# Masked cross-attention followed by a gated feed-forward block with quantised weights

A Trainium2 kernel in raw Bass, and a series of changes to it. Each change is traced through the code, then its result is given.

The kernel writes one instruction stream per engine and orders them only with semaphores. In the attention phase `pipeline` runs 16 batches through four overlapped steps: context load and split, K and V projection, row maxima, then exponentials and the product with V, with operands kept as float16 high and low halves. In the feed-forward phase the 1600 tokens are taken in chunks of 512, 512, 512 and 64; `hidden` loops over 16 hidden blocks while PE, ScalarE, VectorE and Pool hand over `psW`, `sil`, `h32`, `sqb` and `acc`. The banks of `psO` are shared by the transposes, the output projection, the sums of squares and the down projection. Counted increments such as `y_done`, `proj_ps` and `zl_done` decide when each bank may be read or written again.

## The inputs

The reference program's inputs, by name, type and shape:

~~~text
x: float32 [16, 100, 512]
ctx_2048: float32 [16, 361, 512]
mask_BxS2_bf1: bool [16, 361]
L0_xattn_Wq: float32 [512, 512]
L0_xattn_Wk: float32 [512, 128]
L0_xattn_Wv: float32 [512, 128]
L0_xattn_Wo: float32 [512, 512]
L0_ffn_w_gate_up: float32 [4096, 512]
L0_ffn_w_proj: float32 [512, 2048]
~~~

## The kernel

This version passes the check below. Parts that the changes do not touch are left out, as marked.

~~~python
from contextlib import ExitStack
import concourse.bass as bass
import numpy as np
from concourse import mybir
F32 = mybir.dt.float32
F16 = mybir.dt.float16
BF16 = mybir.dt.bfloat16
U8 = mybir.dt.uint8
ALU = mybir.AluOpType
ACT = mybir.ActivationFunctionType
AX = mybir.AxisListType
P = 128
B, SQ, D = 16, 100, 512
SK = 361
G, HPG, DH = 4, 4, 32
NH = G * HPG
HID = 2048
TOK = B * SQ
KC = D // P
KT = -(-SK // P)
SKP = KT * P
NM = HID // P
CH = 512
CHUNKS = [min(CH, TOK - c * CH) for c in range(-(-TOK // CH))]
TILES = [[min(P, n - i * P) for i in range(-(-n // P))] for n in CHUNKS]
UNIT = 1024
NU_GU, NU = NM, NM + NM * D // UNIT
NC = len(CHUNKS)
NT = sum(len(t) for t in TILES)
FIRST = [sum(len(t) for t in TILES[:c]) for c in range(NC)]
SEGMENTS = [[(0, 8, 2)], [(0, 3, 18), (3, 8, None)], [(0, 8, None)], [(0, 8, None)]]
WS = 64.0
ZS = 256.0
LN_EPS = 1e-5
RMS_EPS = float(np.finfo(np.float32).eps)
PSHIFT = float(10 * np.log(2))
SCORE_SCALE = 1.0 / float(np.sqrt(DH))
SCALE_MIN = 9.9837779998779297e-09
MASK_Q, MASK_K = 2048.0, 65504.0
ROW_AUX, ROW_MAX = 96, 126
def count(per, pair, parity, extra):
    return pair * (2 * per) + (per * parity + extra)
def xattn_ffn(nc, x, ctxT, mask, wq, wk, wv, wo, w_gu, w_p, qaux, kaux, kpos, ident_h,
              block_h, ones_h, out):
    with ExitStack() as ctx:
        def sb(name, shape, dt):
            return ctx.enter_context(nc.sbuf_tensor(name, shape, dt))
        def sem(name):
            return ctx.enter_context(nc.semaphore(name))
        q_dram = nc.dram_tensor("q_dram", (2, HPG, P, TOK), F16, kind="Internal").ap()
        k_dram = nc.dram_tensor("k_dram", (2, 2, P, SKP), F16, kind="Internal").ap()
        kvar_dram = nc.dram_tensor("kvar_dram", (B, 3, SKP), F16, kind="Internal").ap()
        any_dram = nc.dram_tensor("any_dram", (B, 1), F32, kind="Internal").ap()
        ident = sb("ident", [P, P], F32)
        block64 = sb("block64", [P, P], F16)
        onesf = sb("onesf", [P, P], F32)
        key_ones = sb("key_ones", [P, 2, DH], F16)
        flag = sb("flag", [P, B], F32)
        minus_half = sb("minus_half", [P, 1], F32)
        oT = sb("oT", [P, 2, HPG, TOK], F16)
        wo_s = sb("wo_s", [P, 2, KC, D], F16)
        xs = sb("xs", [P, 2, 4, D], F32)
        zT = sb("zT", [P, 2, KC, CH], F16)
        zrow = sb("zrow", [P, 2, D], F32)
        stats = sb("stats", [P, 2, 6], F32)
        mv = sb("mv", [P, 2, 2], F32)
        ve = sb("ve", [P, 2, 1], F32)
        rstd = sb("rstd", [P, 2, 1], F32)
        def carve(name, words):
            tile, at = sb(name, [P, words], F32), [0]
            def part(n):
                at[0] += n
                assert at[0] <= words
                return tile[:, at[0] - n:at[0]]
            return tile, part, at
        one, part, _ = carve("one", 2 * NM * CH)
        p32 = part(KT * G * 400).rearrange("p (t g c) -> p t g c", t=KT, g=G)
        ph = part(KT * G * 200).bitcast(F16).rearrange("p (t g c) -> p t g c", t=KT, g=G)
        pl = part(KT * G * 200).bitcast(F16).rearrange("p (t g c) -> p t g c", t=KT, g=G)
        ctx32 = part(2 * KC * SKP).rearrange("p (b k s) -> p b k s", b=2, k=KC)
        ctxs = part(2 * KC * SKP).bitcast(F16).rearrange("p (b h k s) -> p b h k s", b=2, h=2, k=KC)
        h32 = one[:, 0:NM * CH].rearrange("p (m n) -> p m n", m=NM)
        hn = one[:, NM * CH:2 * NM * CH].bitcast(F16).rearrange("p (h m n) -> p h m n", h=2, m=NM)
        w32 = [one[:, 0:2048].rearrange("p (k n) -> p k n", k=KC),
               one[:, 2048:2560].rearrange("p (k n) -> p k n", k=KC),
# ... lines 86 to 88 left out
        maskb = one[0:B, 5504:5504 + SK]
        kvar = one[0:B, 5888:5888 + 3 * SKP // 2].bitcast(F16).rearrange("p (r s) -> p r s", r=3)
        kposs = one[0:B, 6528:6528 + SKP // 2].bitcast(F16)
        mask8 = one[0:B, 6784:6784 + 96].bitcast(U8)[:, 0:SK]
        two, part, _ = carve("two", NU * UNIT // 2)
        w_ffn = two[:, :].bitcast(BF16).rearrange("p (u n) -> p u n", u=NU)
        wq_s = part(KC * D).bitcast(F16).rearrange("p (h k n) -> p h k n", h=2, k=KC)
        wkv_s = part(KC * 2 * P).bitcast(F16).rearrange("p (h v k n) -> p h v k n", h=2, v=2, k=KC)
        kst = part(G * SKP).bitcast(F16).rearrange("p (b g s) -> p b g s", b=2, g=G)
        qst = part(NH * SQ).bitcast(F16).rearrange("p (b n q) -> p b n q", b=2, n=NH)
        vs = part(2 * KT * P).bitcast(F16).rearrange("p (b h t n) -> p b h t n", b=2, h=2, t=KT)
        qstage = part(HPG * CH).bitcast(F16).rearrange("p (h a n) -> p h a n", h=2, a=HPG)
        kh_s = part(SKP).bitcast(F16).rearrange("p (h s) -> p h s", h=2)
        rsum = part(400)
        o32 = part(400)
        wraw = sb("wraw", [P, 2, UNIT], F32)
        wtmp = sb("wtmp", [P, 4, UNIT], BF16)
        wb, wa2, wsg, wsc = (wtmp[:, i, :] for i in range(4))
        mx = sb("mx", [P, NH], F32)
        mc = sb("mc", [NH, SQ], F32)
        mrow = sb("mrow", [NH, 2, SQ], F16)
# ... lines 110 to 114 left out
        psW = ctx.enter_context(nc.psum_tensor("psW", [P, 2, 2, 512], F32))
        psB = ctx.enter_context(nc.psum_tensor("psB", [P, 2, 512], F32))
        psO = ctx.enter_context(nc.psum_tensor("psO", [P, 2, 512], F32))
# ... lines 118 to 148 left out
        def tile_list(c):
            return [(FIRST[c] + i, i, n) for i, n in enumerate(TILES[c])]
        def x_loads(rnd, c, i):
            before = sum(1 for r in range(2) for cc in range(NC) if (r, cc) < (rnd, c)
                         and cc % 2 == c % 2 and i < len(TILES[cc]))
            return 16 * (before + 1)
        def pipeline(fori, step):
            for j in (-2, -1, 0, 1):
                step(*(known(j + d) for d in range(4)))
            with fori(1, B // 2 - 2) as pair:
                for parity in range(2):
                    step(*((pair + (parity + d) // 2, (parity + d) % 2, 2) for d in range(4)))
            for j in range(B - 4, B):
                step(*(known(j + d) for d in range(4)))
        def known(b):
            return (b // 2, b % 2, b) if 0 <= b < B else None
        def hidden(fori, c, body):
            for lo, hi, unit in SEGMENTS[c]:
                if lo == 0 and c == 0:
                    body(0, None if unit is None else unit, True)
                    lo = 1
                with fori(lo, hi) as i:
                    body(2 * i, None if unit is None else unit + 2 * i, False)
        block = ctx.enter_context(nc.Block())
        @block.sync
        def _(sp):
            def wait(*waits):
                waits = [(s, v if isinstance(v, int) else sp.snap(sp.to_reg(v))) for s, v in waits]
                for s, v in waits:
                    sp.wait_ge(s, v)
            def load_x(rnd, c):
                for T, i, n in tile_list(c):
                    sl = (c % 2) * 4 + i
                    if rnd == 0 and c >= 2:
                        sp.wait_ge(z_done, FIRST[c - 2] + i + 1)
                    if rnd == 1 and c < 2:
                        sp.wait_ge(z_done, NT)
# ... lines 186 to 194 left out
            for b in range(2):
                sp.dma_start(kst[ROW_AUX:P, b, :, :], kaux).then_inc(const_ld, 16)
                sp.dma_start(qst[ROW_AUX:P, b, :, :], qaux).then_inc(const_ld, 16)
            sp.dma_start(block64[:, :], block_h).then_inc(const_ld, 16)
            sp.dma_start(key_ones[:, :, :], ones_h).then_inc(const_ld, 16)
            sp.wait_ge(any_done, 2)
# ... lines 201 to 210 left out
            def load_ctx(st):
                pair, par, b = st
                if b >= 2:
                    wait((ctxh_done, count(1, pair, par, -1)),
                         (ctxl_done, count(1, pair, par, -1)))
                sp.dma_start(ctx32[:, par, :, 0:SK], ctxT[2 * pair + par]).then_inc(ctx_ld[par], 16)
            load_ctx(known(0))
            load_ctx(known(1))
            for c, n in enumerate(CHUNKS):
# ... lines 220 to 223 left out
                if c + 2 < NC:
                    load_x(0, c + 2)
            sp.wait_ge(q_wr, 32 * NC)
            def stack_k(st):
                pair, par, b = st
                for half in range(2):
                    wait(((kh_done, kl_done)[half], count(1, pair, par, 1)))
                    sp.dma_start(k_dram[par, half], kh_s[:, half, :]).then_inc(k_wr, 16)
                wait((k_wr, count(32, pair, par, 32)),
# ... lines 233 to 240 left out
            def stack_q(st):
                pair, par, b = st
                for r, half in enumerate((0, 1, 0)):
                    sp.dma_start(qst[r * DH:(r + 1) * DH, par, :, :],
                                 q_dram[half].rearrange("a (g d) t -> d (a g) t", g=G)
                                 [:, :, bass.ds((2 * pair + par) * SQ, SQ)]).then_inc(q_rd[par], 16)
            def max_rows(st):
                pair, par, b = st
                for half in range(2):
                    wait(((mh_done, ml_done)[half], count(1, pair, par, 1)))
                    sp.dma_start(qst[ROW_MAX + half:ROW_MAX + half + 1, par, :, :],
                                 mrow[:, half, :]).then_inc(m_rd[par], 16)
            def step(s3, s2, s1, s0):
                if s0 and s0[2] >= 2:
                    load_ctx(s0)
                if s1:
                    stack_k(s1)
                    stack_q(s1)
                if s2:
                    max_rows(s2)
            pipeline(sp.Fori, step)
            def fetch(unit, par, src, base, first):
                if not first:
                    wait((wb_done, unit - 1), (wa_done, unit - 1), (wg_done, unit - 1))
                sp.dma_start(wraw[:, par, :], src[unit - base]).then_inc(raw_ld[par], 16)
# ... lines 266 to 275 left out
            for c in range(NC):
                for T, i, n in tile_list(c):
                    sl = (c % 2) * 4 + i
                    sp.wait_ge(y_done, T + 1)
                    sp.dma_start(out_rows[T * P:T * P + n, :], xs[0:n, c % 2, i, :]).then_inc(y_st[sl], 16)
                if c + 2 < NC:
                    load_x(1, c + 2)
            for sl in range(8):
                sp.wait_ge(y_st[sl], 16 * sum(1 for c in range(NC) if c % 2 == sl // 4
                                              and sl % 4 < len(TILES[c])))
        @block.gpsimd
        def _(pool):
# ... lines 288 to 304 left out
            def ctx_low(st):
                pair, par, b = st
                pool.wait_ge(ctxh_done, count(1, pair, par, 1))
                if b >= 2:
                    pool.wait_ge(v_ps, count(1, pair, par, -1))
                nc.gpsimd.tensor_tensor(ctxs[:, par, 1, :, :], ctx32[:, par, :, :], ctxs[:, par, 0, :, :],
                                        ALU.subtract).then_inc(ctxl_done, 1)
            def p_low(st, t):
                pair, par, b = st
                pool.wait_ge(ph_v, count(2, pair, par, t + 1))
                if b >= 1:
                    pool.wait_ge(pv_done, count(3, pair, par, t - 2))
                nc.gpsimd.tensor_tensor(pl[:, t, :, :], p32[:, t, :, :], ph[:, t, :, :],
                                        ALU.subtract).then_inc(pl_p, 1)
            def step(s3, s2, s1, s0):
                if s1 and s1[2] == 0:
                    ctx_low(s1)
                if s3:
                    p_low(s3, 0)
                    p_low(s3, 1)
                if s0:
                    ctx_low(s0)
            pipeline(pool.Fori, step)
            for c, n in enumerate(CHUNKS):
# ... lines 329 to 334 left out
                def add_squares(m0, quant, first):
                    for par in range(2):
                        pool.wait_ge(sq_done, m0 + (NM * c + par + 1))
                        if not (first and par == 0):
                            pool.wait_ge(acc_done, m0 + (NM * c + par))
                        nc.gpsimd.tensor_tensor(acc[:, 0:n], acc[:, 0:n], sqb[:, par, 0:n], ALU.add
                                                ).then_inc(acc_done, 1)
                hidden(pool.Fori, c, add_squares)
        @block.scalar
        def _(act):
            def fixed(v):
                return v if isinstance(v, int) else act.snap(act.to_reg(v))
            def z_high(k, bank, i, n, scale):
                act.wait_ge(zt_ps, k + 1)
                nc.scalar.activation(zT[:, 0, :, i * P:i * P + n],
                                     psO[:, bank, :].rearrange("p (k t) -> p k t", k=KC)[:, :, 0:n],
                                     ACT.Copy, scale=scale).then_inc(zh_done, 1)
            w_high = (wq_s[:, 0, :, :], wkv_s[:, 0, 0, :, :], wkv_s[:, 0, 1, :, :], wo_s[:, 0, :, :])
            act.wait_ge(w_ld, 16)
            nc.scalar.activation(w_high[0], w32[0], ACT.Copy, scale=WS).then_inc(w_hi, 1)
            for c, cols in enumerate(CHUNKS):
                for T, i, n in tile_list(c):
# ... lines 357 to 359 left out
                if c == 0:
                    for i in range(1, 4):
                        act.wait_ge(w_ld, 16 * (i + 1))
                        nc.scalar.activation(w_high[i], w32[i], ACT.Copy, scale=WS).then_inc(w_hi, 1)
                if c:
                    act.wait_ge(q_wr, 32 * c)
                for hh in range(HPG):
                    act.wait_ge(q_ps, HPG * c + hh + 1)
                    nc.scalar.activation(qstage[:, 0, hh, 0:cols], psW[:, hh // 2, hh % 2, 0:cols],
                                         ACT.Copy, scale=SCORE_SCALE / WS).then_inc(qh_done, 1)
            def ctx_high(st):
                pair, par, b = st
                act.wait_ge(ctx_ld[par], pair * 16 + 16)
                if b >= 2:
                    act.wait_ge(v_ps, count(1, pair, par, -1))
                    act.wait_ge(ctxl_done, count(1, pair, par, -1))
                nc.scalar.activation(ctxs[:, par, 0, :, :], ctx32[:, par, :, :], ACT.Copy).then_inc(ctxh_done, 1)
            def k_high(st):
                pair, par, b = st
                act.wait_ge(k_ps, count(1, pair, par, 1))
                if b >= 1:
                    act.wait_ge(k_wr, count(32, pair, par, 0))
                else:
                    act.wait_ge(flag_ld, 16)
                nc.scalar.activation(kh_s[:, 0, :], psW[:, 1, 0, 0:SKP], ACT.Copy,
                                     scale=flag[:, bass.ds(fixed(2 * pair + par), 1)]).then_inc(kh_done, 1)
            def v_high(st):
                pair, par, b = st
                act.wait_ge(v_ps, count(1, pair, par, 1))
                if b >= 2:
                    act.wait_ge(pv_done, count(3, pair, par, -3))
                nc.scalar.activation(vs[:, par, 0, :, :],
                                     psW[:, 1, 0, 0:SKP].rearrange("p (t n) -> p t n", t=KT),
                                     ACT.Copy, scale=1.0 / WS).then_inc(vh_done, 1)
            def exp(st, t, g):
                pair, par, b = st
                n = 4 * t + g
                act.wait_ge(b_ps, count(12, pair, par, n + 1))
                if b == 0 and n == 0:
                    act.wait_ge(w_hi, 4)
                    act.wait_ge(w_lo, 4)
                    act.wait_ge(flag_w, 32)
                if b >= 1 and g == 0:
                    if t < 2:
                        act.wait_ge(pl_p, count(2, pair, par, t - 1))
                    else:
                        act.wait_ge(pl_v, count(1, pair, par, 0))
                nc.scalar.activation(p32[:, t, g, :], psB[:, n % 2, 0:400], ACT.Exp).then_inc(exp_done, 1)
            def p_high(st, t):
                pair, par, b = st
                act.wait_ge(exp_done, count(12, pair, par, 4 * t + 4))
                if b >= 1:
                    act.wait_ge(pv_done, count(3, pair, par, t - 2))
                    act.wait_ge(pl_v, count(1, pair, par, 0))
                nc.scalar.activation(ph[:, t, :, :], p32[:, t, :, :], ACT.Copy).then_inc(ph_a, 1)
            def o_high(st):
                pair, par, b = st
                act.wait_ge(o_done, count(1, pair, par, 1))
                nc.scalar.activation(oT[:, 0, :, bass.ds(fixed((2 * pair + par) * SQ), SQ)],
                                     o32.rearrange("p (a q) -> p a q", a=HPG), ACT.Copy).then_inc(oh_done, 1)
            def step(s3, s2, s1, s0):
                if s1 and s1[2] == 0:
                    ctx_high(s1)
                if s1:
                    k_high(s1)
                if s3:
                    for g in range(G):
                        exp(s3, 0, g)
                if s0:
                    ctx_high(s0)
                if s3:
                    for t in (1, 2):
                        for g in range(G):
                            exp(s3, t, g)
                    p_high(s3, 2)
                if s1:
                    v_high(s1)
                if s3:
                    o_high(s3)
            pipeline(act.Fori, step)
            def quant(unit, par):
                act.wait_ge(raw_ld[par], (unit - par) * 8 + 16)
                if not isinstance(unit, int) or unit:
                    act.wait_ge(w_ready, unit)
                nc.scalar.activation(wa2, wraw[:, par, :], ACT.Abs, scale=2.0).then_inc(wa_done, 1)
                nc.scalar.activation(wb, wraw[:, par, :], ACT.Copy).then_inc(wb_done, 1)
                nc.scalar.activation(wsg, wraw[:, par, :], ACT.Sign).then_inc(wg_done, 1)
            def norm_high(c, m, par):
                act.wait_ge(n_done, m + (NM * c + 1))
                m = fixed(m)
                nc.scalar.activation(hn[:, 0, m, 0:CHUNKS[c]], h32[:, m, 0:CHUNKS[c]], ACT.Copy
                                     ).then_inc(nh_done, 1)
            def hn_free(c):
                act.wait_ge(proj_ps, FIRST[c] + len(TILES[c]))
            def root(c):
                act.wait_ge(rt_done, c + 1)
                nc.scalar.activation(rinv[:, 0:CHUNKS[c]], rinv[:, 0:CHUNKS[c]], ACT.Sqrt
                                     ).then_inc(sqrt_done, 1)
            quant(0, 0)
            quant(1, 1)
            for c, n in enumerate(CHUNKS):
                if c:
                    act.wait_ge(gu_ps, NM * c)
                for T, i, rows in tile_list(c):
                    z_high(NT + T, 1, i, rows, ZS)
                if c:
                    root(c - 1)
                if c >= 2:
                    hn_free(c - 2)
                def body(m0, unit, first):
                    for par in range(2):
# ... lines 471 to 475 left out
                        if not first:
                            act.wait_ge(h_done, m0 + (NM * c + par - 1))
                        nc.scalar.activation(sil[:, par, 0:n], psW[:, par, 0, 0:n], ACT.Silu,
                                             scale=1.0 / ZS).then_inc(sil_done, 1)
                    for par in range(2):
                        act.wait_ge(h_done, m0 + (NM * c + par + 1))
                        if not first:
                            act.wait_ge(acc_done, m0 + (NM * c + par - 1))
                        nc.scalar.activation(sqb[:, par, 0:n], h32[:, fixed(m0 + par), 0:n], ACT.Square
                                             ).then_inc(sq_done, 1)
                hidden(act.Fori, c, body)
            root(NC - 1)
            hn_free(NC - 2)
            with act.Fori(0, NM) as m:
                norm_high(NC - 1, m, 0)
        @block.vector
        def _(dve):
            V = nc.vector
# ... lines 494 to 504 left out
            def z_of(k, c, i, n):
                dve.wait_ge(rstd_done, k + 1)
                if k >= 2:
                    dve.wait_ge(zt_ps, k - 1)
                V.tensor_scalar(zrow[0:n, k % 2, :], xs[0:n, c % 2, i, :], mv[0:n, k % 2, 0:1],
                                rstd[0:n, k % 2, :], ALU.subtract, ALU.mult).then_inc(z_done, 1)
            def z_low(k, bank, i, n, scale):
                dve.wait_ge(zh_done, k + 1)
                V.scalar_tensor_tensor(out=zT[:, 1, :, i * P:i * P + n],
                                       in0=psO[:, bank, :].rearrange("p (k t) -> p k t", k=KC)[:, :, 0:n],
                                       scalar=scale, in1=zT[:, 0, :, i * P:i * P + n],
                                       op0=ALU.mult, op1=ALU.subtract).then_inc(zl_done, 1)
            w_low = (wq_s[:, :, :, :], wkv_s[:, :, 0, :, :], wkv_s[:, :, 1, :, :], wo_s[:, :, :, :])
            def split_w(i):
                dve.wait_ge(w_hi, i + 1)
                V.scalar_tensor_tensor(out=w_low[i][:, 1, :, :], in0=w32[i], scalar=WS,
                                       in1=w_low[i][:, 0, :, :], op0=ALU.mult, op1=ALU.subtract
                                       ).then_inc(w_lo, 1)
# ... lines 523 to 557 left out
            def k_low(st):
                pair, par, b = st
                dve.wait_ge(kh_done, count(1, pair, par, 1))
                if b >= 1:
                    dve.wait_ge(k_wr, count(32, pair, par, 0))
                V.scalar_tensor_tensor(out=kh_s[:, 1, :], in0=psW[:, 1, 0, 0:SKP],
                                       scalar=flag[:, bass.ds(2 * pair + par, 1)], in1=kh_s[:, 0, :],
                                       op0=ALU.mult, op1=ALU.subtract).then_inc(kl_done, 1)
            def v_low(st):
                pair, par, b = st
                dve.wait_ge(vh_done, count(1, pair, par, 1))
                V.scalar_tensor_tensor(out=vs[:, par, 1, :, :],
                                       in0=psW[:, 1, 0, 0:SKP].rearrange("p (t n) -> p t n", t=KT),
                                       scalar=1.0 / WS, in1=vs[:, par, 0, :, :],
                                       op0=ALU.mult, op1=ALU.subtract).then_inc(vl_done, 1)
            def maxima(st, u):
                pair, par, b = st
                dve.wait_ge(a_ps, count(8, pair, par, u + 1))
                if b >= 1 and u == 0:
                    dve.wait_ge(mt_ps, count(1, pair, par, 0))
                V.tensor_reduce(mx[0:SQ, 2 * u:2 * u + 2], psW[0:SQ, u % 2, :, 0:SK], AX.X, ALU.max,
                                negate=True).then_inc(max_done, 1)
            def max_split(st):
                pair, par, b = st
                dve.wait_ge(mt_ps, count(1, pair, par, 1))
                if b >= 1:
                    before = pair if par else pair - 1
                    dve.wait_ge(ml_done, count(1, pair, par, 0))
                    dve.wait_ge(m_rd[1 - par], before * 32 + 32)
                V.tensor_scalar(mc[:, :], psW[0:NH, 0, 0, 0:SQ], PSHIFT, None, ALU.add).then_inc(mc_done, 1)
                dve.wait_ge(mc_done, count(1, pair, par, 1))
                V.tensor_copy(mrow[:, 0, :], mc[:, :]).then_inc(mh_done, 1)
                dve.wait_ge(mh_done, count(1, pair, par, 1))
                V.tensor_tensor(mrow[:, 1, :], mc[:, :], mrow[:, 0, :], ALU.subtract).then_inc(ml_done, 1)
            def p_high(st, t):
                pair, par, b = st
                dve.wait_ge(exp_done, count(12, pair, par, 4 * t + 4))
                if b >= 1:
                    dve.wait_ge(pv_done, count(3, pair, par, t - 2))
                V.tensor_copy(ph[:, t, :, :], p32[:, t, :, :]).then_inc(ph_v, 1)
            def p_low(st, t):
                pair, par, b = st
                dve.wait_ge(ph_a, count(1, pair, par, 1))
                if b >= 1:
                    dve.wait_ge(pv_done, count(3, pair, par, t - 2))
                V.tensor_tensor(pl[:, t, :, :], p32[:, t, :, :], ph[:, t, :, :], ALU.subtract).then_inc(pl_v, 1)
# ... lines 604 to 614 left out
            def o_low(st):
                pair, par, b = st
                dve.wait_ge(oh_done, count(1, pair, par, 1))
                at = bass.ds((2 * pair + par) * SQ, SQ)
                V.tensor_tensor(oT[:, 1, :, at], o32.rearrange("p (a q) -> p a q", a=HPG), oT[:, 0, :, at],
                                ALU.subtract).then_inc(ol_done, 1)
            def step(s3, s2, s1, s0):
                if s1:
                    k_low(s1)
                for u in range(8):
                    if s2:
                        maxima(s2, u)
                    if s3 and u == 2:
                        p_high(s3, 0)
                    if s3 and u == 5:
                        p_high(s3, 1)
                if s2:
                    max_split(s2)
                if s3:
                    p_low(s3, 2)
                    attended(s3)
                if s1:
                    v_low(s1)
                if s3:
                    o_low(s3)
# ... lines 640 to 655 left out
            def norm(c, m):
                n = CHUNKS[c]
                V.scalar_tensor_tensor(out=h32[:, m, 0:n], in0=h32[:, m, 0:n], scalar=ZS, in1=rinv[:, 0:n],
                                       op0=ALU.mult, op1=ALU.mult).then_inc(n_done, 1)
            def norm_low(c, m):
                n = CHUNKS[c]
                dve.wait_ge(nh_done, m + (NM * c + 1))
                V.tensor_tensor(hn[:, 1, m, 0:n], h32[:, m, 0:n], hn[:, 0, m, 0:n], ALU.subtract
                                ).then_inc(nl_done, 1)
            def inverse_rms(c):
# ... lines 666 to 674 left out
                if c:
                    dve.wait_ge(proj_ps, FIRST[c])
            def result(c):
                for T, i, n in tile_list(c):
                    dve.wait_ge(proj_ps, T + 1)
                    V.scalar_tensor_tensor(out=xs[0:n, c % 2, i, :], in0=psO[0:n, i % 2, :], scalar=1.0 / ZS,
                                           in1=xs[0:n, c % 2, i, :], op0=ALU.mult, op1=ALU.add
                                           ).then_inc(y_done, 1)
            dve.wait_ge(oh_done, B)
            dve.wait_ge(ol_done, B)
# ... lines 685 to 687 left out
            for c, n in enumerate(CHUNKS):
# ... lines 689 to 702 left out
                def body(m0, unit, first):
# ... lines 704 to 706 left out
                    for par in range(2):
# ... lines 708 to 713 left out
                        if c:
                            dve.wait_ge(nl_done, m0 + (NM * (c - 1) + par + 1))
                        V.scalar_tensor_tensor(out=h32[:, m, 0:n], in0=psW[:, par, 1, 0:n], scalar=1.0 / ZS,
                                               in1=sil[:, par, 0:n], op0=ALU.mult, op1=ALU.mult
                                               ).then_inc(h_done, 1)
                hidden(dve.Fori, c, body)
                if c:
                    result(c - 1)
            inverse_rms(NC - 1)
            with dve.Fori(0, NM) as m:
                norm(NC - 1, m)
                dve.wait_ge(n_done, m + (NM * (NC - 1) + 1))
                norm_low(NC - 1, m)
            result(NC - 1)
        @block.tensor
        def _(pe):
            def product(dst, pairs):
                for i, (left, right) in enumerate(pairs):
                    last = nc.tensor.matmul(dst, left, right, start=(i == 0), stop=(i == len(pairs) - 1))
                return last
            HALVES = ((0, 0), (0, 1), (1, 0))
            def turn(k, bank, n):
                pe.wait_ge(z_done, k + 1)
                for kk in range(KC):
                    last = nc.tensor.transpose(psO[:, bank, kk * P:kk * P + n],
                                               zrow[0:n, k % 2, kk * P:(kk + 1) * P], ident[0:n, 0:n])
                last.then_inc(zt_ps, 1)
            pe.wait_ge(const_ld, 16 * 7)
            for c, cols in enumerate(CHUNKS):
# ... lines 743 to 749 left out
                    pe.wait_ge(ql_done, HPG * c)
                for hh in range(HPG):
                    product(psW[:, hh // 2, hh % 2, 0:cols],
                            [(wq_s[:, a, k, hh * P:(hh + 1) * P], zT[:, b, k, 0:cols])
                             for k in range(KC) for a, b in HALVES]).then_inc(q_ps, 1)
            def k_proj(st):
                pair, par, b = st
                pe.wait_ge(ctxl_done, count(1, pair, par, 1))
                if b == 0:
                    pe.wait_ge(w_lo, 3)
                    pe.wait_ge(ql_done, HPG * NC)
                else:
                    pe.wait_ge(vl_done, count(1, pair, par, 0))
                product(psW[:, 1, 0, 0:SKP],
                        [(wkv_s[:, a, 0, k, :], ctxs[:, par, h, k, :])
                         for k in range(KC) for a, h in HALVES]).then_inc(k_ps, 1)
            def v_proj(st):
                pair, par, b = st
                pe.wait_ge(kl_done, count(1, pair, par, 1))
                if b >= 1:
                    pe.wait_ge(max_done, count(8, pair, par, 0))
                for t in range(KT):
                    last = product(psW[:, 1, 0, t * P:(t + 1) * P],
                                   [(ctxs[:, par, h, k, t * P:(t + 1) * P], wkv_s[:, a, 1, k, :])
                                    for k in range(KC) for a, h in HALVES])
                last.then_inc(v_ps, 1)
            def score_rows(st, u):
                pair, par, b = st
                if u == 0:
                    pe.wait_ge(k_rd[par], pair * 112 + 112)
                    pe.wait_ge(q_rd[par], pair * 48 + 48)
                    if b >= 1:
                        pe.wait_ge(mc_done, count(1, pair, par, 0))
                elif u == 1:
                    if b < B - 1:
                        pe.wait_ge(kl_done, count(1, pair, par, 2))
                    else:
                        pe.wait_ge(vl_done, B)
                else:
                    pe.wait_ge(max_done, count(8, pair, par, u - 1))
                for e in range(2):
                    n = 2 * u + e
                    last = nc.tensor.matmul(psW[0:SQ, u % 2, e, 0:SK], qst[0:ROW_MAX, par, n, :],
                                            kst[0:ROW_MAX, par, n % G, 0:SK], start=True, stop=True)
                last.then_inc(a_ps, 1)
            def max_turn(st):
                pair, par, b = st
                pe.wait_ge(max_done, count(8, pair, par, 8))
                nc.tensor.transpose(psW[0:NH, 0, 0, 0:SQ], mx[0:SQ, :], ident[0:SQ, 0:SQ]).then_inc(mt_ps, 1)
            def score_cols(st, n):
                pair, par, b = st
# ... lines 801 to 808 left out
            def attend(st, t):
# ... lines 810 to 819 left out
                for bank, half, probs in ((0, 0, ph), (0, 0, pl), (0, 1, ph), (1, None, ph), (1, None, pl)):
                    for g in range(G):
                        left = ones if half is None else vs[:, par, half, t, g * DH:(g + 1) * DH]
                        last = nc.tensor.matmul(
                            psO[g * DH:(g + 1) * DH, bank, 0:400], left, probs[:, t, g, :],
                            start=(t == 0 and probs is ph and half != 1),
                            stop=(t == KT - 1 and (half == 1 or (half is None and probs is pl))))
                last.then_inc(pv_done, 1)
            def step(s3, s2, s1, s0):
                if s1:
                    k_proj(s1)
                order = "B B A B A B A B A B A B A B 0 A B A B T B B 1 2".split()
                n = u = 0
                for what in order:
                    if what == "B":
                        if s3:
                            score_cols(s3, n)
                        n += 1
                    elif what == "A":
                        if s2:
                            score_rows(s2, u)
                        u += 1
                    elif what == "T":
                        if s2:
                            max_turn(s2)
                    elif s3:
                        attend(s3, int(what))
                if s1:
                    v_proj(s1)
            pipeline(pe.Fori, step)
            def project(T, c, i, n):
                pe.wait_ge(w_lo, 4)
                if T:
                    pe.wait_ge(x1_done, T)
                if T == 0:
                    pe.wait_ge(ol_done, B)
                if c >= 2:
                    pe.wait_ge(y_done, FIRST[c - 1])
                at = c * CH + i * P
                product(psO[0:n, 0, :], [(oT[:, a, k, at:at + n], wo_s[:, b, k, :])
                                         for k in range(KC) for a, b in HALVES]).then_inc(wo_ps, 1)
            def scales(unit, par):
                pe.wait_ge(wa_done, unit + 1)
                if isinstance(unit, int) and unit == 0:
                    pe.wait_ge(exp_done, 12 * B)
                else:
                    pe.wait_ge(scale_done, unit)
                for e in range(2):
                    last = nc.tensor.matmul(psB[:, e, :], block64[:, :], wa2[:, e * 512:(e + 1) * 512],
                                            start=True, stop=True)
                last.then_inc(quant_ps, 1)
            def square_sums(c):
                pe.wait_ge(acc_done, NM * (c + 1))
                if c == NC - 1:
                    pe.wait_ge(y_done, FIRST[c])
                pe.wait_ge(zl_done, NT + FIRST[min(c + 1, NC - 1)] + len(TILES[min(c + 1, NC - 1)]))
                nc.tensor.matmul(psO[:, 1, 0:CHUNKS[c]], onesf[:, :], acc[:, 0:CHUNKS[c]],
                                 start=True, stop=True).then_inc(rms_ps, 1)
            def down(c):
                pe.wait_ge(w_ready, NU)
                pe.wait_ge(nl_done, NM * (c + 1))
                pe.wait_ge(rt_done, c + 1)
                for T, i, n in tile_list(c):
                    if i < 2:
                        pe.wait_ge(x1_done, FIRST[min(c + 1, NC - 1)] + len(TILES[min(c + 1, NC - 1)]))
                        if T:
                            pe.wait_ge(y_done, T if i == 0 else T - 1)
                    else:
                        pe.wait_ge(y_done, T - 1)
                    product(psO[0:n, i % 2, :],
                            [(hn[:, h, m, i * P:i * P + n], w_ffn[:, NU_GU + m // 2, (m % 2) * D:(m % 2 + 1) * D])
                             for m in range(NM) for h in range(2)]).then_inc(proj_ps, 1)
            scales(0, 0)
            scales(1, 1)
            for c, n in enumerate(CHUNKS):
                tiles = tile_list(c)
                project(*tiles[0][:1], c, *tiles[0][1:])
                for e, (T, i, rows) in enumerate(tiles):
# ... lines 898 to 902 left out
                    if c:
                        pe.wait_ge(y_done, FIRST[c - 1])
                        if c >= 2:
                            pe.wait_ge(rt_done, c - 1)
                    turn(NT + T, 1, rows)
                if c:
                    square_sums(c - 1)
                pe.wait_ge(zl_done, NT + FIRST[c] + len(tiles))
                def body(m0, unit, first):
                    for par in range(2):
                        if unit is not None:
                            scales(unit + par, par)
                        M = m0 + (NM * c + par)
                        if not first:
                            pe.wait_ge(h_done, M - 1)
                        if c == 0:
                            pe.wait_ge(w_ready, m0 + (par + 1))
                        for e in range(2):
                            last = product(psW[:, par, e, 0:n],
                                           [(w_ffn[:, m0 + par, k * 256 + e * P:k * 256 + (e + 1) * P],
                                             zT[:, h, k, 0:n]) for k in range(KC) for h in range(2)])
                        last.then_inc(gu_ps, 1)
                hidden(pe.Fori, c, body)
                if c:
                    down(c - 1)
            square_sums(NC - 1)
            down(NC - 1)
_OUTS = [((B, SQ, D), "float32")]
def constants():
    f16 = np.float16
    slope = np.float32(2.0 ** (-8.0 / NH)) ** np.arange(1, NH + 1, dtype=np.float32)
    order = [g * HPG + a for a in range(HPG) for g in range(G)]
    slope = slope[order].astype(np.float64)
    qaux = np.zeros((P - ROW_AUX, NH, SQ), f16)
    off = -slope[:, None] * np.arange(SQ)[None, :]
    for row, v in ((0, np.repeat(slope[:, None], SQ, 1)), (3, off)):
        hi = v.astype(f16)
        lo = (v - hi.astype(np.float64)).astype(f16)
        if row == 0:
            qaux[0], qaux[1] = hi, lo
        else:
            qaux[3], qaux[4] = hi, lo
    qaux[2] = MASK_Q
    kaux = np.zeros((P - ROW_AUX, G, SKP), f16)
    for row in (3, 4, ROW_MAX - ROW_AUX, ROW_MAX - ROW_AUX + 1):
        kaux[row, :, :SK] = 1.0
    kpos = np.zeros((B, SKP), f16)
    kpos[:, :SK] = np.arange(SK)
    key_ones = np.ones((P, 2, DH), f16)
    key_ones[SK - (KT - 1) * P:, 1] = 0.0
    block = np.kron(np.eye(2), np.full((64, 64), 2.0 ** -7)).astype(f16)
    return {"qaux": qaux, "kaux": kaux, "kpos": kpos, "ident": np.eye(P, dtype=np.float32),
            "block64": block, "key_ones": key_ones}
def layouts(x, ctx_2048, mask_BxS2_bf1, L0_xattn_Wq, L0_xattn_Wk, L0_xattn_Wv, L0_xattn_Wo,
            L0_ffn_w_gate_up, L0_ffn_w_proj):
    def rows(w):
        return w.reshape(KC, P, -1).transpose(1, 0, 2)
    wq = L0_xattn_Wq.reshape(KC, P, G, HPG, DH).transpose(1, 0, 3, 2, 4).reshape(P, KC, D)
    wo = L0_xattn_Wo.reshape(G, HPG, DH, D).transpose(0, 2, 1, 3).reshape(P, HPG, D)
    gu = L0_ffn_w_gate_up.reshape(2, NM, P, KC, P).transpose(1, 4, 3, 0, 2).reshape(NM, P, UNIT)
    p = L0_ffn_w_proj.reshape(D, NM // 2, 2, P).transpose(1, 3, 2, 0).reshape(NM // 2, P, UNIT)
    return {"x": x, "ctxT": ctx_2048.reshape(B, SK, KC, P).transpose(0, 3, 2, 1),
            "mask": mask_BxS2_bf1.view(np.uint8), "wq": wq, "wk": rows(L0_xattn_Wk),
            "wv": rows(L0_xattn_Wv), "wo": wo, "w_gu": gu, "w_p": p}
def kernel(**inputs):
    import concourse.bacc as _bacc
    from concourse.bass_utils import run_bass_kernel_spmd as _run
    nc = _bacc.Bacc("TRN2", target_bir_lowering=False, num_devices=1)
    arrays, args = {}, []
    for name, a in {**layouts(**{k: np.asarray(v) for k, v in inputs.items()}), **constants()}.items():
        a = np.ascontiguousarray(a)
        arrays[f"in_{name}"] = a
        args.append(nc.dram_tensor(f"in_{name}", a.shape, mybir.dt.from_np(a.dtype), kind="ExternalInput").ap())
    for i, (shape, dtype) in enumerate(_OUTS):
        args.append(nc.dram_tensor(f"out_{i}", shape, mybir.dt.from_np(np.dtype(dtype)), kind="ExternalOutput").ap())
# ... lines 978 to 981 left out
~~~

## The check

Each version is built for the chip and then run in the instruction-level simulator with its race detector on. The run must end, and the outputs must be finite and agree with the reference within bounds. A version can fail by a data race (a PSUM bank conflict among them), a semaphore race, a deadlock, NaN or inf, wrong values, a read of memory that it has not written, or a refusal by the build. The simulator fills memory that was never written with NaN and refuses most reads of bytes that still belong to an earlier tile.

## Change 1, to the kernel above

~~~diff
--- before.py
+++ after.py
@@ -52,7 +52,7 @@
         kvar_dram = nc.dram_tensor("kvar_dram", (B, 3, SKP), F16, kind="Internal").ap()
         any_dram = nc.dram_tensor("any_dram", (B, 1), F32, kind="Internal").ap()
         ident = sb("ident", [P, P], F32)
-        block64 = sb("block64", [P, P], F16)
+        block64 = sb("block64", [P, P], BF16)
         onesf = sb("onesf", [P, P], F32)
         key_ones = sb("key_ones", [P, 2, DH], F16)
         flag = sb("flag", [P, B], F32)
@@ -415,7 +415,7 @@
             def o_high(st):
                 pair, par, b = st
                 act.wait_ge(o_done, count(1, pair, par, 1))
-                nc.scalar.activation(oT[:, 0, :, bass.ds(fixed((2 * pair + par) * SQ), SQ)],
+                nc.scalar.activation(oT[:, 0, :, bass.ds((2 * pair + par) * SQ, SQ)],
                                      o32.rearrange("p (a q) -> p a q", a=HPG), ACT.Copy).then_inc(oh_done, 1)
             def step(s3, s2, s1, s0):
                 if s1 and s1[2] == 0:
@@ -446,7 +446,6 @@
                 nc.scalar.activation(wsg, wraw[:, par, :], ACT.Sign).then_inc(wg_done, 1)
             def norm_high(c, m, par):
                 act.wait_ge(n_done, m + (NM * c + 1))
-                m = fixed(m)
                 nc.scalar.activation(hn[:, 0, m, 0:CHUNKS[c]], h32[:, m, 0:CHUNKS[c]], ACT.Copy
                                      ).then_inc(nh_done, 1)
             def hn_free(c):
@@ -929,6 +928,7 @@
             down(NC - 1)
 _OUTS = [((B, SQ, D), "float32")]
 def constants():
+    import ml_dtypes
     f16 = np.float16
     slope = np.float32(2.0 ** (-8.0 / NH)) ** np.arange(1, NH + 1, dtype=np.float32)
     order = [g * HPG + a for a in range(HPG) for g in range(G)]
@@ -950,7 +950,7 @@
     kpos[:, :SK] = np.arange(SK)
     key_ones = np.ones((P, 2, DH), f16)
     key_ones[SK - (KT - 1) * P:, 1] = 0.0
-    block = np.kron(np.eye(2), np.full((64, 64), 2.0 ** -7)).astype(f16)
+    block = np.kron(np.eye(2), np.full((64, 64), 2.0 ** -7)).astype(ml_dtypes.bfloat16)
     return {"qaux": qaux, "kaux": kaux, "kpos": kpos, "ident": np.eye(P, dtype=np.float32),
             "block64": block, "key_ones": key_ones}
 def layouts(x, ctx_2048, mask_BxS2_bf1, L0_xattn_Wq, L0_xattn_Wk, L0_xattn_Wv, L0_xattn_Wo,
~~~

The change stores `block64` and its host constant in bfloat16 instead of float16, and lets `o_high` and `norm_high` index with loop expressions directly instead of passing them through `fixed`. Two things are to be checked: whether the ScalarE activations in `o_high` and `norm_high` address the intended slices of `oT`, `hn` and `h32` from unsnapped expressions, and whether `block64` agrees in dtype with its DMA source and suits the matmul with `wa2`.

`pipeline(act.Fori, step)` calls `o_high(s3)` with `(pair, parity, 2)` for `pair` 1 to 5, and with integers for batches 0, 1 and 12 to 15. So `(2 * pair + par) * SQ` goes from 0 to 1500 in steps of 100, and the last slice ends at column 1600, which is `TOK`. `norm_high(NC - 1, m, 0)` puts one `m`, 0 to 15, into both `hn[:, 0, m, 0:CHUNKS[c]]` and `h32[:, m, 0:CHUNKS[c]]`, each with `NM` = 16 rows. The variables belong to ScalarE's own `act.Fori` and keep their value through a trip; an index expression over them is lowered to register operations. The slices are the intended ones, and the waits on `o_done` and `n_done` are untouched.

`block` is now bfloat16, and `dram_tensor` takes its dtype from `a.dtype`, so `sp.dma_start(block64[:, :], block_h)` copies bfloat16 to bfloat16 without a cast. `wa2` is a slice of the `BF16` tensor `wtmp`, so the matmul's two operands share a dtype. The values 0 and `2.0 ** -7` are exact in bfloat16, so `psB` receives the same products.

Verdict: it passes the check.

Result: the version passed the check.

## Change 2, on top of change 1

~~~diff
--- before.py
+++ after.py
@@ -415,7 +415,7 @@
             def o_high(st):
                 pair, par, b = st
                 act.wait_ge(o_done, count(1, pair, par, 1))
-                nc.scalar.activation(oT[:, 0, :, bass.ds((2 * pair + par) * SQ, SQ)],
+                nc.scalar.activation(oT[:, 0, :, bass.ds(fixed((2 * pair + par) * SQ), SQ)],
                                      o32.rearrange("p (a q) -> p a q", a=HPG), ACT.Copy).then_inc(oh_done, 1)
             def step(s3, s2, s1, s0):
                 if s1 and s1[2] == 0:
@@ -446,6 +446,7 @@
                 nc.scalar.activation(wsg, wraw[:, par, :], ACT.Sign).then_inc(wg_done, 1)
             def norm_high(c, m, par):
                 act.wait_ge(n_done, m + (NM * c + 1))
+                m = fixed(m)
                 nc.scalar.activation(hn[:, 0, m, 0:CHUNKS[c]], h32[:, m, 0:CHUNKS[c]], ACT.Copy
                                      ).then_inc(nh_done, 1)
             def hn_free(c):
@@ -869,8 +870,6 @@
                 last.then_inc(quant_ps, 1)
             def square_sums(c):
                 pe.wait_ge(acc_done, NM * (c + 1))
-                if c == NC - 1:
-                    pe.wait_ge(y_done, FIRST[c])
                 pe.wait_ge(zl_done, NT + FIRST[min(c + 1, NC - 1)] + len(TILES[min(c + 1, NC - 1)]))
                 nc.tensor.matmul(psO[:, 1, 0:CHUNKS[c]], onesf[:, :], acc[:, 0:CHUNKS[c]],
                                  start=True, stop=True).then_inc(rms_ps, 1)
~~~

The change passes the indices in `o_high` and `norm_high` through `fixed` again and removes the last chunk's wait on `y_done` from `square_sums`. Two things are to be checked: whether every read of `psO[:, 1, :]` by `result(NC - 2)` is ordered before the matmul of `square_sums(NC - 1)` writes that bank, and whether the snapped indices select the same slices of `oT`, `hn` and `h32` as the loop expressions.

`result(2)` reads `psO[0:n, i % 2, :]` for T = 8 to 11, so T = 9 and T = 11 read `psO[:, 1, :]`. On PE, `down(2)` writes T = 11 into that bank after `pe.wait_ge(y_done, T - 1)`, a count of 10, and raises `proj_ps` to 12, which releases the VectorE read. `square_sums(3)` comes next on PE. Its wait on `zl_done` is for 26, a count PE already passed before the last chunk's `hidden`. Its wait on `acc_done` is for 64, which follows from `h_done`, and VectorE raises `h_done` in `hidden(dve.Fori, c, body)`, before `result(c - 1)` begins.

PE therefore knows only `y_done` >= 10. The matmul with `start=True` may write `psO[:, 1, 0:64]` while VectorE reads T = 11 from the same bank, or before it. The Trainium skill, "PSUM — Partial Sum Buffer", states that two engines on one bank and quadrant collide without arbitration.

`fixed` returns an integer as it is and snaps an expression to the same value, so the slices of `oT`, `hn` and `h32` are unchanged.

Verdict: it fails with a data race.

Result: the version failed with a data race.

~~~text
PsumBankConflict: PSUM bank conflict (core 0): DVE READ(psO) and the earlier PE WRITE(psO) both use PSUM bank 7, partitions 0-31, and nothing orders them: the earlier instruction is PE instruction #4104 and engine DVE is only synchronized with PE instructions through #4103. Two engines may not access one 2048-byte PSUM bank within the same 32-partition quadrant at the same time, reads included and whether or not their bytes overlap (here partitions 0-127 on PE and 0-127 on DVE): the bank is one single-ported RAM per partition and the hardware does not arbitrate. On trn2 the NEFF runs to completion and NRT reports TRAINIUM_NC_ERROR_TYPE_PSUM_COLLISION (NRT_EXEC_COMPLETED_WITH_ERR, code 1004), a colliding read can return corrupted data and a colliding Activation or DVE write is mostly dropped; measured for every pairing of a PE write, an Activation read or write and a DVE read or write in one block, clean across quadrants and across banks. Order the two with a semaphore wait, or put them on different banks. (neuron-cc's scheduler fences such pairs, in a pass concourse does not run; Tile serializes the accesses to each PSUM bank.)
[cut]
~~~

## Change 3, to the kernel above

~~~diff
--- before.py
+++ after.py
@@ -382,7 +382,7 @@
                 else:
                     act.wait_ge(flag_ld, 16)
                 nc.scalar.activation(kh_s[:, 0, :], psW[:, 1, 0, 0:SKP], ACT.Copy,
-                                     scale=flag[:, bass.ds(fixed(2 * pair + par), 1)]).then_inc(kh_done, 1)
+                                     scale=flag[:, bass.ds(2 * pair + par, 1)]).then_inc(kh_done, 1)
             def v_high(st):
                 pair, par, b = st
                 act.wait_ge(v_ps, count(1, pair, par, 1))
@@ -415,7 +415,7 @@
             def o_high(st):
                 pair, par, b = st
                 act.wait_ge(o_done, count(1, pair, par, 1))
-                nc.scalar.activation(oT[:, 0, :, bass.ds(fixed((2 * pair + par) * SQ), SQ)],
+                nc.scalar.activation(oT[:, 0, :, bass.ds((2 * pair + par) * SQ, SQ)],
                                      o32.rearrange("p (a q) -> p a q", a=HPG), ACT.Copy).then_inc(oh_done, 1)
             def step(s3, s2, s1, s0):
                 if s1 and s1[2] == 0:
~~~

The change removes `fixed` from two ScalarE offsets, so that the `scale` column of `flag` in `k_high` and the `oT` slice in `o_high` are given as loop expressions. Two things are to be checked: whether `k_high` can take its per-partition `scale` from `flag` at an unsnapped offset and reads the column of the current batch, and whether `o_high` writes the `oT` columns that `o_low` reads for the same batch.

`k_high` receives `s1`, which inside the loop is `(pair + 1, parity, 2)` for `pair` 1 to 5, batches 4 to 13; batches 0 to 3, 14 and 15 come as integers. In either form `2 * pair + par` of the tuple is the batch number, 0 to 15, and `flag` has `B` = 16 columns. `bass.ds(2 * pair + par, 1)` gives a `[128, 1]` operand. The Trainium skill, "ScalarE: Activation LUTs", lists such a per-partition pointer as a legal scale. The expression is over ScalarE's own loop variable and is lowered to register operations, so it follows each trip. `k_low` scales the same sums with the same column, so the high and low halves agree.

`o_high` and `o_low` both receive `s3`, which is `(pair, parity, 2)` in the loop. The first writes `oT[:, 0, :, ...]` at `(2 * pair + par) * SQ` for 100 columns, and the second reads `at`, built from the same expression. `o_low` waits for `oh_done` to reach `2 * pair + par + 1`, the count `o_high` gives after that batch. Batch 5, for example, is columns 500 to 599 in both.

Verdict: it passes the check.

Result: the version passed the check.

## Change 4, to the kernel above

~~~diff
--- before.py
+++ after.py
@@ -765,11 +765,10 @@
                          for k in range(KC) for a, h in HALVES]).then_inc(k_ps, 1)
             def v_proj(st):
                 pair, par, b = st
-                pe.wait_ge(kl_done, count(1, pair, par, 1))
                 if b >= 1:
                     pe.wait_ge(max_done, count(8, pair, par, 0))
                 for t in range(KT):
-                    last = product(psW[:, 1, 0, t * P:(t + 1) * P],
+                    last = product(psW[:, 1, 1, t * P:(t + 1) * P],
                                    [(ctxs[:, par, h, k, t * P:(t + 1) * P], wkv_s[:, a, 1, k, :])
                                     for k in range(KC) for a, h in HALVES])
                 last.then_inc(v_ps, 1)
~~~

The change makes `v_proj` write its products to `psW[:, 1, 1, :]` instead of `psW[:, 1, 0, :]` and removes its wait on `kl_done`. Two things are to be checked: whether `v_high` and `v_low` read the bank that `v_proj` writes, and whether the remaining waits order `v_proj` against every other access to `psW[:, 1, 1, :]`, including those of `score_rows` and `maxima`.

`v_high` and `v_low` still read `psW[:, 1, 0, 0:SKP]`, which holds the sums of `k_proj`, in later steps partly overwritten by `score_rows`, while `v_proj` now writes `psW[:, 1, 1, ...]`. Thus `vs` would not receive the V sums, a second fault that the final comparison of outputs could show.

The new bank itself is ordered. For batch 0, `k_proj` has already waited on PE for `ql_done` to reach `HPG * NC`. For batch b >= 1, `pe.wait_ge(max_done, count(8, pair, par, 0))` waits for 8b, every `maxima` read of the batches before b. Later `score_rows` matmuls follow on PE, whose matmuls complete in program order.

The old bank is not. In the first step, batch 0, `k_high` raises `kh_done` to 1 and releases `k_low` on VectorE, which reads `psW[:, 1, 0, 0:SKP]`. PE goes from `k_proj` to `v_proj` without `kl_done`, so `v_ps` can reach 1 while `k_low` is reading. For batch 0 `v_high` waits only for `v_ps`, and it reads the same bank on ScalarE. The Trainium skill, "PSUM — Partial Sum Buffer", counts two engines' reads of one bank and quadrant as a collision. This race comes in the first step, long before outputs are compared.

Verdict: it fails with a data race.

Result: the version failed with a data race.

~~~text
PsumBankConflict: PSUM bank conflict (core 0): Activation READ(psW) and the earlier DVE READ(psW) both use PSUM bank 2, partitions 0-31, and nothing orders them: the earlier instruction is DVE instruction #81 and engine Activation is only synchronized with DVE instructions through #80. Two engines may not access one 2048-byte PSUM bank within the same 32-partition quadrant at the same time, reads included and whether or not their bytes overlap (here partitions 0-127 on DVE and 0-127 on Activation): the bank is one single-ported RAM per partition and the hardware does not arbitrate. On trn2 the NEFF runs to completion and NRT reports TRAINIUM_NC_ERROR_TYPE_PSUM_COLLISION (NRT_EXEC_COMPLETED_WITH_ERR, code 1004), a colliding read can return corrupted data and a colliding Activation or DVE write is mostly dropped; measured for every pairing of a PE write, an Activation read or write and a DVE read or write in one block, clean across quadrants and across banks. Order the two with a semaphore wait, or put them on different banks. (neuron-cc's scheduler fences such pairs, in a pass concourse does not run; Tile serializes the accesses to each PSUM bank.)
[cut]
~~~
